# A change to a kernel

A Trainium2 kernel in Tile for eight cores. Each change is traced through the code before it is run; then its result is given, and at the end why.

## The inputs

From the reference program:

~~~python
kernel_name = 'mk_prb_d1_jaxref_r8_b3f696'
~~~

The reference program's inputs, by name, type and shape, before any split over the cores:

~~~text
L0_attn_hidden_states: bfloat16 [16, 512, 128]
L0_attn_Wq: bfloat16 [128, 256]
L0_attn_Wk: bfloat16 [128, 256]
L0_attn_Wv: bfloat16 [128, 128]
L0_attn_Wo: bfloat16 [128, 128]
L0_ffn_gate_w: bfloat16 [8, 128]
L0_ffn_lb_bias: bfloat16 [8]
L0_ffn_expert_gate_w: bfloat16 [8, 64, 128]
L0_ffn_expert_up_w: bfloat16 [8, 64, 128]
L0_ffn_expert_down_w: bfloat16 [8, 128, 64]
L0_ffn_shared_gate_w: bfloat16 [128, 128]
L0_ffn_shared_up_w: bfloat16 [128, 128]
L0_ffn_shared_down_w: bfloat16 [128, 128]
~~~

## The kernel

This version passes the check below.

~~~python
from contextlib import ExitStack
import concourse.bass as bass
import concourse.tile as tile
from concourse import mybir
from concourse.libnrt import PhysicalAddress
from concourse.replica_groups import get_dma_mask_from_physical, logical_to_physical_core_id
F32 = mybir.dt.float32
BF = mybir.dt.bfloat16
AF = mybir.ActivationFunctionType
ALU = mybir.AluOpType
AX = mybir.AxisListType
GROUPS = [list(range(8))]
BIG = 1.0e30
def input_shard_spec():
    return {"L0_attn_hidden_states": (("core_a", "core_b", "hbm"), None, None)}
def kernel(tc, ins, outs):
    nc = tc.nc
    x = ins["L0_attn_hidden_states"]
    out = outs[0]
    with ExitStack() as st:
        cp = st.enter_context(tc.tile_pool(name="const", bufs=1))
        wp = st.enter_context(tc.tile_pool(name="work", bufs=2))
        pp = st.enter_context(tc.tile_pool(name="probs", bufs=4))
        ps = st.enter_context(tc.tile_pool(name="psum", bufs=1, space=bass.MemoryType.PSUM))
        st.enter_context(tc.manual_schedule())
        vec, act = nc.vector.tensor_copy, nc.scalar.copy
        def ra(dt=F32):
            return ps.tile([128, 512 if dt == F32 else 1024], dt, name="ra", tag="ra", bufs=3)
        def accbank(dt=F32):
            return ps.tile([128, 512 if dt == F32 else 1024], dt, name="acc", tag="acc", bufs=1)
        def ms(dt=F32):
            return ps.tile([128, 512 if dt == F32 else 1024], dt, name="ms", tag="ms", bufs=2)
        xs = cp.tile([128, 2, 4, 128], BF, name="xs")
        xv = x.rearrange("b (p i) d -> p b i d", i=4)
        wq = cp.tile([128, 256], BF, name="wq")
        wk = cp.tile([128, 256], BF, name="wk")
        wv = cp.tile([128, 128], BF, name="wv")
        wo = cp.tile([128, 128], BF, name="wo")
        gw = cp.tile([8, 128], BF, name="gw")
        lb = cp.tile([128, 8], BF, name="lb")
        wgn = cp.tile([128, 5, 128], BF, name="wgn")
        wun = cp.tile([128, 5, 128], BF, name="wun")
        wdn = cp.tile([128, 5, 128], BF, name="wdn")
        nc.sync.dma_start(out=xs[:, 0], in_=xv[:, 0])
        nc.scalar.dma_start(out=wk[:], in_=ins["L0_attn_Wk"][:, :])
        nc.sync.dma_start(out=xs[:, 1], in_=xv[:, 1])
        nc.scalar.dma_start(out=wq[:], in_=ins["L0_attn_Wq"][:, :])
        nc.sync.dma_start(out=wv[:], in_=ins["L0_attn_Wv"][:, :])
        kpad = cp.tile([128, 2, 4, 8, 2, 64], BF, name="kpad")
        zt = cp.tile([128, 1024], BF, name="zt")
        def kzero(hf, lo, hi):
            nc.sync.dma_start(out=kpad[:, hf, lo:hi].rearrange("k p j c t -> k p (j c t)"), in_=zt[:].unsqueeze(1).broadcast_to([128, hi - lo, 1024]))
        nc.sync.dma_start(out=gw[:], in_=ins["L0_ffn_gate_w"][:, :])
        nc.sync.dma_start(out=lb[:], in_=ins["L0_ffn_lb_bias"].rearrange("(o e) -> o e", o=1).broadcast_to([128, 8]))
        for t, a, g in ((wgn, "L0_ffn_expert_gate_w", "L0_ffn_shared_gate_w"), (wun, "L0_ffn_expert_up_w", "L0_ffn_shared_up_w")):
            nc.sync.dma_start(out=t[:, 4, :], in_=ins[g][:, :])
            nc.sync.dma_start(out=t[:, 0:4, :], in_=ins[a].rearrange("(c e) i h -> (e i) c h", e=2))
        def late_loads():
            kzero(1, 0, 4)
            nc.sync.dma_start(out=wdn[:, 0:4, :].rearrange("h c (e i) -> h (c e) i", e=2), in_=ins["L0_ffn_expert_down_w"].rearrange("e h i -> h e i"))
            nc.sync.dma_start(out=wdn[:, 4, :], in_=ins["L0_ffn_shared_down_w"][:, :])
            nc.sync.dma_start(out=wo[:], in_=ins["L0_attn_Wo"][:, :])
            kzero(0, 0, 2)
        ident = cp.tile([128, 128], BF, name="ident")
        md = cp.tile([128, 768], BF, name="md")
        c16 = cp.tile([128, 3, 128], BF, name="c16")
        onesf = cp.tile([128, 1], F32, name="onesf")
        sts = cp.tile([128, 16], F32, name="sts")
        onesb = cp.tile([128, 128], BF, name="onesb")
        vs = [cp.tile([128, 3, 8, 18], BF, name=f"vs{b}") for b in range(2)]
        cm = cp.tile([128, 2], F32, name="cm")
        emat = cp.tile([128, 4, 128], BF, name="emat")
        selT = cp.tile([128, 1024], BF, name="selT")
        vb = [cp.tile([128, 8, 8, 18], BF, name=f"vb{b}") for b in range(2)]
        pds = [cp.tile([128, 8, 128], BF, name=f"pd{k}") for k in range(4)]
        mhalf = cp.tile([128, 4], F32, name="mhalf")
        ve = cp.tile([128, 8], F32, name="ve")
        half = cp.tile([1, 2, 128], F32, name="half")
        nc.vector.memset(md[:], 1.0)
        nc.gpsimd.memset(ident[:], 1.0)
        nc.gpsimd.affine_select(out=ident[:], in_=ident[:], pattern=[[-1, 128]], compare_op=ALU.is_equal, fill=0.0, base=0, channel_multiplier=1)
        for c in range(2):
            nc.vector.tensor_reduce(out=cm[:, c:c + 1], in_=ident[:].rearrange("k (p c f) -> k p c f", c=2, f=16)[:, :, c, :], axis=AX.XY, op=ALU.add)
        nc.vector.memset(vb[0][:], 0.0)
        for c in range(2):
            nc.vector.memset(vb[0][64 * c:64 * c + 64, :, :, 9 * c + 8], 1.0)
        nc.gpsimd.memset(zt[:].bitcast(F32), 0.0)
        for lo, w in ((0, 128), (512, 64)):
            for c in range(2):
                sl = md[64 * c:64 * c + 64, lo:lo + 4 * w].rearrange("p (k s) -> p k s", k=4)
                nc.gpsimd.affine_select(out=sl, in_=sl, pattern=[[0, 4], [1, w]], compare_op=ALU.is_ge, fill=0.0, base=0, channel_multiplier=-1)
        nc.gpsimd.memset(mhalf[:], -0.5)
        nc.gpsimd.memset(c16[:, 0, :], 16.0)
        nc.gpsimd.memset(c16[:, 2, 0:64], 0.0)
        nc.gpsimd.tensor_scalar(c16[:, 1, :], md[:, 0:128], 16.0, None, ALU.mult)
        nc.gpsimd.tensor_scalar(c16[:, 2, 64:128], md[:, 512:576], 16.0, None, ALU.mult)
        for k in range(4):
            nc.gpsimd.memset(pds[k][:, 4:8, 0:64], 0.0)
        def late_consts():
            nc.gpsimd.memset(vb[1][:].bitcast(F32), 0.0)
            for c in range(2):
                nc.gpsimd.memset(vb[1][64 * c:64 * c + 64, :, :, 9 * c + 8], 1.0)
        def mk_emat():
            act(emat[:].rearrange("k c (e f) -> k c e f", e=2), ident[:, 0:8].rearrange("k (c e) -> k c e", e=2).unsqueeze(3).broadcast_to([128, 4, 2, 64]))
        def late_consts2():
            nc.gpsimd.memset(selT[:].bitcast(F32), 0.0)
            nc.gpsimd.memset(onesf[:], 1.0)
            nc.gpsimd.memset(half[:], 0.0)
            nc.gpsimd.memset(half[:, 0, 0:64], 1.0)
            nc.gpsimd.memset(half[:, 1, 64:128], 1.0)
        nc.gpsimd.memset(onesb[:], 1.0)
        kzero(0, 2, 4)
        st6 = cp.tile([128, 8, 6], F32, name="st6")
        mv = cp.tile([128, 8, 2], F32, name="mv")
        rstd = cp.tile([128, 8], F32, name="rstd")
        nmr = cp.tile([128, 8], F32, name="nmr")
        xn = cp.tile([128, 8, 128], BF, name="xn")
        xnT = cp.tile([128, 1024], BF, name="xnT")
        xT = cp.tile([128, 1024], BF, name="xT")
        qT = cp.tile([128, 2, 1024], BF, name="qT")
        kT = cp.tile([128, 2, 2, 8, 2, 64], BF, name="kT")
        def kspread(b, ch):
            for pl in range(4):
                if b or ch or pl >= 2:
                    rows = slice(32 * pl, 32 * pl + 32)
                    nc.sync.dma_start(out=kpad[rows, ch, pl], in_=kT[rows, ch, b])
        sd = cp.tile([128, 4], F32, name="sd")
        epst = cp.tile([128, 1], F32, name="epst")
        nc.vector.memset(epst[:], 1e-5)
        nc.scalar.preload_act_table(AF.Sqrt)
        def stats(b):
            for i in range(4 * b, 4 * b + 4):
                nc.vector.bn_stats(out=st6[:, i, :], in_=xs[:, b, i % 4, :])
            for i in range(4 * b, 4 * b + 4):
                nc.vector.bn_aggr(out=mv[:, i, :], in_=st6[:, i, :])
            bs = slice(4 * b, 4 * b + 4)
            if b == 0:
                nc.scalar.activation(sd[:], mv[:, bs, 1], AF.Sqrt, bias=epst[:], scale=1.0)
                nc.scalar.preload_act_table(AF.Silu)
                nc.vector.reciprocal(rstd[:, bs], sd[:])
            else:
                nc.gpsimd.tensor_scalar(ve[:, bs], mv[:, bs, 1], 1e-5, None, ALU.add)
                nc.gpsimd.tensor_tensor(rstd[:, bs], ve[:, bs], mhalf[:], ALU.pow)
        def norm(b):
            bs = slice(4 * b, 4 * b + 4)
            for i in range(4 * b, 4 * b + 4):
                nc.vector.tensor_scalar(xn[:, i, :], xs[:, b, i % 4, :], mv[:, i, 0:1], rstd[:, i:i + 1], ALU.subtract, ALU.mult)
            nc.vector.scalar_tensor_tensor(nmr[:, bs], mv[:, bs, 0], -1.0, rstd[:, bs], ALU.mult, ALU.mult)
        def xnt(b):
            tp = ms(BF)
            for i in range(4):
                nc.tensor.transpose(tp[:, 128 * i:128 * i + 128], xn[:, 4 * b + i, :], ident[:])
            act(xnT[:, 512 * b:512 * b + 512].rearrange("k (p i) -> k p i", i=4), tp[:, 0:512].rearrange("k (i p) -> k p i", i=4))
        def kproj(b, ch, al):
            ts = slice(512 * b, 512 * b + 512)
            kp = [al()]
            nc.tensor.matmul(kp[0][:], wk[:, 128 * ch:128 * ch + 128], xnT[:, ts], start=True, stop=True)
            if b == ch == 0:
                kp.append(al())
                nc.tensor.matmul(kp[1][:], wk[:, 128 * ch:128 * ch + 128], xnT[:, ts], start=True, stop=True)
            kv = [k[:].rearrange("k (j t) -> k j t", j=8) for k in kp]
            nc.vector.tensor_scalar(kT[:, ch, b, :, 0, :], kv[0], cm[:, 0:1], None, ALU.mult)
            if b == ch == 0:
                nc.scalar.activation(kT[:, ch, b, :, 1, :], kv[-1], AF.Copy, scale=cm[:, 1:2])
            else:
                nc.vector.tensor_scalar(kT[:, ch, b, :, 1, :], kv[-1], cm[:, 1:2], None, ALU.mult)
        def qproj(b, ch):
            t0 = 512 * b
            if b == ch == 0:
                for al, eng, lo in ((ra, act, 0), (ms, vec, 256)):
                    qp = al()
                    nc.tensor.matmul(qp[:, 0:256], wq[:, 0:128], xnT[:, lo:lo + 256], start=True, stop=True)
                    eng(qT[:, 0, lo:lo + 256], qp[:, 0:256])
                return
            qp = ms()
            nc.tensor.matmul(qp[:], wq[:, 128 * ch:128 * ch + 128], xnT[:, t0:t0 + 512], start=True, stop=True)
            act(qT[:, ch, t0:t0 + 512], qp[:])
        def vproj(b):
            vp = ms()
            vv = vp[:].rearrange("t (j n) -> t j n", j=8)
            wvv = wv[:].rearrange("k (p c d) -> k p c d", c=2, d=8)
            for j in range(8):
                for c in range(2):
                    nc.tensor.matmul(vv[64 * c:64 * c + 64, j, :], xnT[:, 512 * b + 64 * j:512 * b + 64 * j + 64], wvv[:, :, c, :], start=True, stop=True)
            for c in range(2):
                (act if b else vec)(vb[b][64 * c:64 * c + 64, :, :, 9 * c:9 * c + 8], vp[64 * c:64 * c + 64, :].rearrange("t (j p d) -> t j p d", j=8, p=8))
        def vsum(b):
            for i in range(3):
                nc.gpsimd.tensor_tensor(vs[b][:, i], vb[b][:, 2 * i], vb[b][:, 2 * i + 1], ALU.add)
                if i:
                    nc.gpsimd.tensor_tensor(vs[b][:, i], vs[b][:, i], vs[b][:, i - 1], ALU.add)
        gwT = cp.tile([128, 8], BF, name="gwT")
        lg = cp.tile([128, 8, 8], F32, name="lg")
        t2 = cp.tile([128, 8, 8], F32, name="t2")
        gs = cp.tile([128, 8], F32, name="gs")
        mx = cp.tile([128, 8, 8], F32, name="mx")
        stt = cp.tile([128, 8, 16], F32, name="stt")
        sg = cp.tile([128, 8, 8], F32, name="sg")
        dn = cp.tile([128, 8], F32, name="dn")
        selm = cp.tile([128, 8, 8], BF, name="selm")
        mine = cp.tile([1, 16], F32, name="mine")
        every = cp.tile([1, 8, 16], F32, name="every")
        tot = cp.tile([1, 16], F32, name="tot")
        wm = cp.tile([1, 8], F32, name="wm")
        wmc = cp.tile([128, 4], F32, name="wmc")
        sel = stt[:, :, 8:16]
        def r_g():
            tg = ms(BF)
            nc.tensor.transpose(tg[:, 0:8], gw[:], ident[0:8, 0:8])
            nc.scalar.copy(gwT[:], tg[:, 0:8])
        def r_gs():
            gp = ms()
            nc.tensor.matmul(gp[:, 0:8], onesb[:], gwT[:], start=True, stop=True)
            nc.scalar.copy(gs[:], gp[:, 0:8])
            nc.gpsimd.tensor_tensor(t2[:], gs[:].unsqueeze(1).broadcast_to([128, 8, 8]), nmr[:].unsqueeze(2).broadcast_to([128, 8, 8]), ALU.mult)
            nc.gpsimd.tensor_tensor(t2[:], t2[:], lb[:].unsqueeze(1).broadcast_to([128, 8, 8]), ALU.add)
        def r_x():
            tp = ms(BF)
            for i in range(8):
                nc.tensor.transpose(tp[:, 128 * i:128 * i + 128], xs[:, i // 4, i % 4, :], ident[:])
            nc.vector.tensor_copy(xT[:], tp[:])
        def r_l():
            lp = ms()
            for i in range(8):
                nc.tensor.matmul(lp[:, 8 * i:8 * i + 8], xT[:, 128 * i:128 * i + 128], gwT[:], start=True, stop=True)
            nc.vector.tensor_tensor(lg[:], lp[:, 0:64].rearrange("t (i e) -> t i e", i=8), rstd[:].unsqueeze(2).broadcast_to([128, 8, 8]), ALU.mult)
            nc.gpsimd.tensor_tensor(lg[:], lg[:], t2[:], ALU.add)
        def r_3():
            nc.scalar.activation(sg[:], lg[:], AF.Tanh, scale=0.5)
            for i in range(8):
                nc.vector.max(out=mx[:, i, :], in_=lg[:, i, :])
            nc.vector.tensor_tensor(sel, lg[:], mx[:, :, 1:2].broadcast_to([128, 8, 8]), ALU.is_ge)
            nc.gpsimd.tensor_scalar(selm[:], sel, 1.0, BIG, ALU.subtract, ALU.mult)
            nc.gpsimd.tensor_scalar(sg[:], sg[:], 0.5, 0.5, ALU.mult, ALU.add)
            nc.gpsimd.tensor_tensor(sg[:], sg[:], sel, ALU.mult)
        def r_3b():
            nc.vector.tensor_reduce(out=dn[:], in_=sg[:], axis=AX.X, op=ALU.add)
            nc.vector.tensor_scalar(dn[:], dn[:], 1e-8, None, ALU.add)
            nc.vector.reciprocal(dn[:], dn[:])
            nc.gpsimd.tensor_tensor(stt[:, :, 0:8], sg[:], dn[:].unsqueeze(2).broadcast_to([128, 8, 8]), ALU.mult)
        def r_4():
            tsel = ms(BF)
            for i in range(8):
                nc.tensor.transpose(tsel[0:8, 128 * i:128 * i + 128], selm[:, i, :], ident[:])
            act(selT[0:8, :].rearrange("k (b p i) -> k b p i", b=2, i=4), tsel[0:8, :].rearrange("k (b i p) -> k b p i", b=2, i=4))
        def r_5a():
            nc.vector.tensor_reduce(out=sts[:], in_=stt[:].rearrange("t i f -> t f i"), axis=AX.X, op=ALU.add)
        def r_5b():
            sp = ms()
            nc.tensor.matmul(sp[0:1, 0:16], onesf[:], sts[:], start=True, stop=True)
            nc.vector.tensor_copy(mine[:], sp[0:1, 0:16])
        def r_6a():
            nc.vector.tensor_reduce(out=tot[:], in_=every[:].rearrange("p r f -> p f r"), axis=AX.X, op=ALU.add)
            nc.vector.tensor_scalar(tot[:, 8:16], tot[:, 8:16], 1.0, None, ALU.max)
            nc.vector.reciprocal(tot[:, 8:16], tot[:, 8:16])
            nc.vector.tensor_tensor(wm[:], tot[:, 0:8], tot[:, 8:16], ALU.mult)
        def r_6b():
            wmp = ms()
            wmv = wm[:].rearrange("p (c e) -> p e c", e=2)
            for e in range(2):
                nc.tensor.matmul(wmp[:, 0:4], half[:, e, :], wmv[:, e, :], start=(e == 0), stop=(e == 1))
            nc.vector.tensor_copy(wmc[:], wmp[:, 0:4])
            nc.gpsimd.tensor_tensor(wds[:], wdT[:, 0:4, :], wmc[:].unsqueeze(2).broadcast_to([128, 4, 128]), ALU.mult)
        def bcast(k, dst, src):
            inc = cc.remote_dma_broadcast_einops(dst, src, remote_sem=cc.sems[k], repeat="R p f -> S p R f")
            cc.wait_inc(cc.sems[k], inc, acquire=[dst])
        def router6():
            nc.vector.tensor_reduce(out=tot[:], in_=every[:].rearrange("p r f -> p f r"), axis=AX.X, op=ALU.add)
            nc.vector.tensor_scalar(tot[:, 8:16], tot[:, 8:16], 1.0, None, ALU.max)
            nc.vector.reciprocal(tot[:, 8:16], tot[:, 8:16])
            nc.vector.tensor_tensor(wm[:], tot[:, 0:8], tot[:, 8:16], ALU.mult)
            wmp = ms()
            wmv = wm[:].rearrange("p (c e) -> p e c", e=2)
            for e in range(2):
                nc.tensor.matmul(wmp[:, 0:4], half[:, e, :], wmv[:, e, :], start=(e == 0), stop=(e == 1))
            nc.vector.tensor_copy(wmc[:], wmp[:, 0:4])
            nc.gpsimd.tensor_tensor(wds[:], wdT[:, 0:4, :], wmc[:].unsqueeze(2).broadcast_to([128, 4, 128]), ALU.mult)
        wgT = cp.tile([128, 5, 128], BF, name="wgT")
        wuT = cp.tile([128, 5, 128], BF, name="wuT")
        wdT = cp.tile([128, 5, 128], BF, name="wdT")
        wds = cp.tile([128, 4, 128], BF, name="wds")
        hT = cp.tile([128, 5, 1024], BF, name="hT")
        def wtr(d, src, eng, al=None):
            tw = (al or ms)(BF)
            for c in range(5):
                nc.tensor.transpose(tw[:, 128 * c:128 * c + 128], src[:, c, :], ident[:])
            eng(d[:].rearrange("p c f -> p (c f)"), tw[:, 0:640])
        def ffn(b, c, al=None):
            al = al or ms
            ts = slice(512 * b, 512 * b + 512)
            g = al()
            nc.tensor.matmul(g[:], wgT[:, c, :], xnT[:, ts], start=True, stop=(c == 4))
            if c < 4:
                nc.tensor.matmul(g[:], emat[:, c, :], selT[:, ts], start=False, stop=True)
            u = al()
            nc.tensor.matmul(u[:], wuT[:, c, :], xnT[:, ts], start=True, stop=True)
            sl = wp.tile([128, 512], BF, name="sl")
            nc.scalar.activation(sl[:], g[:], AF.Silu)
            nc.vector.tensor_tensor(hT[:, c, ts], u[:], sl[:], ALU.mult)
        ob = [cp.tile([128, 512], BF, name=f"ob{b}") for b in range(2)]
        allb = [cp.tile([128, 8, 512], BF, name=f"allb{b}") for b in range(2)]
        ats = [cp.tile([128, 4, 128], BF, name=f"at{b}") for b in range(2)]
        prs = {}
        accs = {}
        def scores(n):
            b, hf, pl = n // 8, n // 4 % 2, n % 4
            t0 = 512 * b
            rows = slice(32 * pl, 32 * pl + 32)
            r = [ra(), ra(), ra()]
            d = ps.tile([128, 1024], F32, name="rd", tag="rd", bufs=1)
            pr = pp.tile([128, 3, 512], BF, name="pr")
            y = pp.tile([128, 768], BF, name="y")
            pd = pds[n % 4]
            def mm(o, j, a, e):
                if n < 2:
                    k_, q_ = kT[rows, hf, b, j], qT[rows, hf, t0 + a:t0 + e]
                else:
                    k_, q_ = kpad[:, hf, pl, j], qT[:, hf, t0 + a:t0 + e]
                nc.tensor.matmul(o, k_.rearrange("k c t -> k (c t)"), q_, start=True, stop=True, skip_group_check=True)
            def off(k):
                if k < 2:
                    mm(r[k][:, 0:384], k, 128, 512)
                    mm(r[k][:, 384:512], k + 4, 384, 512)
                else:
                    mm(r[2][:, 0:256], 2, 256, 512)
                    mm(r[2][:, 256:512], 3, 256, 512)
                nc.scalar.activation(pr[:, k, :], r[k][:], AF.Square, bias=4.0, scale=1.0)
            off(0)
            for j in range(8):
                if j % 2 == 0:
                    mm(d[:, 64 * j:64 * j + 128], j, 64 * j, 64 * j + 128)
                else:
                    mm(d[:, 512 + 32 * (j - 1):512 + 32 * (j - 1) + 64], j, 64 * j, 64 * j + 64)
            nc.vector.scalar_tensor_tensor(y[:], d[:, 0:768], 4.0, md[:], ALU.add, ALU.mult)
            off(1)
            off(2)
            ye = y[:, 0:512].rearrange("p (k s) -> p k s", k=4)
            yo = y[:, 512:768].rearrange("p (k s) -> p k s", k=4)
            fast = n >= 14 or n in (0, 1, 2, 4, 6, 10)
            (nc.vector if fast else nc.gpsimd).tensor_tensor(pd[:, 0:4, :], ye, ye, ALU.mult)
            (nc.vector if n >= 14 else nc.gpsimd).tensor_tensor(pd[:, 4:8, 64:128], yo, yo, ALU.mult)
            prs[n] = (pr, pd)
        def av(n):
            b, hf, pl = n // 8, n // 4 % 2, n % 4
            if pl == 0:
                acc = accs[b, hf] = accbank()[:, 0:288].rearrange("t (i p n) -> t i p n", i=4, p=4)
                first = True
                for i in range(4):
                    if b or hf:
                        terms = [(0, vs[b][:, i - 1])] if i else []
                    else:
                        terms = [(0, vb[b][:, j]) for j in range(2 * i)]
                    terms += [(1, vb[b][:, 2 * i]), (2, vb[b][:, 2 * i + 1])]
                    for k, v in terms:
                        nc.tensor.matmul(acc[:, i].rearrange("t p n -> t (p n)"), c16[:, k, :], v[:, 4 * hf:4 * hf + 4, :].rearrange("t p n -> t (p n)"), start=first, stop=False, skip_group_check=True)
                        first = False
            acc = accs[b, hf]
            pr, pd = prs.pop(n)
            def blk(j, i):
                if j // 2 == i:
                    return pd[:, 4 * (j % 2) + j // 2, :]
                if j < 2:
                    return pr[:, j, 128 * (i - 1):128 * i]
                if j < 4:
                    return pr[:, 2, 256 * (j - 2) + 128 * (i - 2):256 * (j - 2) + 128 * (i - 1)]
                return pr[:, j - 4, 384:512]
            for i in range(4):
                for j in range(2 * i + 2):
                    nc.tensor.matmul(acc[:, i, pl, :], blk(j, i), vb[b][:, j, 4 * hf + pl, :], start=False, stop=(j == 2 * i + 1), skip_group_check=True)
            if pl == 3:
                src = acc
                if n < 15:
                    src = wp.tile([128, 4, 4, 18], F32, name="accs")
                    act(src[:], acc)
                def normalize():
                    rc = wp.tile([128, 4, 8], F32, name="rc")
                    av_ = src[:].rearrange("t i p (c n) -> t i (p c) n", c=2)
                    nc.vector.tensor_scalar(rc[:], av_[:, :, :, 8], 32e-9, None, ALU.add)
                    nc.vector.reciprocal(rc[:], rc[:])
                    nc.vector.tensor_tensor(
                        ats[b][:, :, 64 * hf:64 * hf + 64].rearrange("t i (q d) -> t i q d", d=8), av_[:, :, :, 0:8],
                        rc[:].unsqueeze(3).broadcast_to([128, 4, 8, 8]), ALU.mult)
                later.append(normalize)
        later = []
        fin = {}
        def fin_t(b):
            tp = ms(BF)
            for i in range(4):
                nc.tensor.transpose(tp[:, 128 * i:128 * i + 128], ats[b][:, i, :], ident[:])
            aT = fin[b, "a"] = wp.tile([128, 512], BF, name="aT")
            nc.vector.tensor_copy(aT[:], tp[:, 0:512])
        def fin_d(b, cs=(4, 0, 1, 2, 3)):
            first = (b, "o") not in fin
            if first:
                fin[b, "o"] = ms()
            op = fin[b, "o"]
            for c in cs:
                w = wds[:, c, :] if c < 4 else wdT[:, 4, :]
                for i in range(4):
                    nc.tensor.matmul(op[:, 128 * i:128 * i + 128], hT[:, c, 512 * b + i:512 * b + 512:4], w, start=first, stop=False, skip_group_check=True)
                    first = False
        def fin_o(b):
            op, aT = fin[b, "o"], fin[b, "a"]
            for i in range(4):
                nc.tensor.matmul(op[:, 128 * i:128 * i + 128], aT[:, i:512:4], wo[:], start=False, stop=True, skip_group_check=True)
            nc.vector.tensor_tensor(ob[b][:], op[:], xs[:, b].rearrange("p i d -> p (i d)"), ALU.add)
        def ship(b):
            ov = out.rearrange("(r b) (p i) d -> p b r (i d)", b=2, i=4)[:, b]
            for arm in tc.SwitchCoreId([mybir.EngineType.Pool, mybir.EngineType.SP], n=128):
                rank = arm.logical % 8
                home = logical_to_physical_core_id(arm.logical - rank, arm.node_id_4)
                if rank:
                    dst = PhysicalAddress.from_phys(home, node_id=arm.node_id_4)
                    cc.remote_dma(allb[b][:, rank, :], ob[b][:], remote_sem=cc.sems[1 + b], pid=dst.pnc, routing_id=dst.rid, dma_engine_mask=get_dma_mask_from_physical(arm.pa.phys, home))
                else:
                    total = sum(bin(get_dma_mask_from_physical(logical_to_physical_core_id(arm.logical + r, arm.node_id_4), home)).count("1") for r in range(1, 8))
                    nc.sync.dma_start(out=ov[:, 0], in_=ob[b][:])
                    cc.wait_inc(cc.sems[1 + b], total, acquire=[allb[b][:]])
                    nc.sync.dma_start(out=ov[:, 1:8], in_=allb[b][:, 1:8])
        cc = st.enter_context(tc.collective(replica_groups=GROUPS, shared_outs=[every[:], allb[0][:], allb[1][:]], sems=3))
        wu = ms()
        for _ in range(36):
            nc.tensor.matmul(wu[:, 0:128], ident[:], ident[:], start=True, stop=True)
        stats(0)
        norm(0)
        stats(1)
        xnt(0)
        kproj(0, 0, ra)
        qproj(0, 0)
        kspread(0, 0)
        late_loads()
        r_x()
        r_g()
        norm(1)
        wtr(wgT, wgn, act, accbank)
        late_consts()
        late_consts2()
        fill = {
            0: [r_gs, lambda: vproj(0)],
            1: [lambda: kproj(0, 1, ms), lambda: kspread(0, 1), lambda: qproj(0, 1)],
            2: [r_l, lambda: xnt(1), None, lambda: wtr(wuT, wun, act)],
            3: [r_3, lambda: kproj(1, 0, ms), lambda: kspread(1, 0), mk_emat],
            4: [lambda: qproj(1, 0), lambda: vsum(0), lambda: vproj(1)],
            5: [lambda: wtr(wdT, wdn, act), r_3b, None, lambda: ffn(0, 4)],
            6: [lambda: vsum(1), r_4, r_5a],
            7: [r_5b, None, lambda: ffn(0, 0)],
            8: [lambda: kproj(1, 1, ms), lambda: kspread(1, 1), lambda: qproj(1, 1), lambda: bcast(0, every[:], mine[:])],
            9: [None, lambda: ffn(0, 1)],
            10: [None, lambda: ffn(0, 2)],
            11: [r_6a, None, lambda: ffn(0, 3)],
            12: [r_6b, None, lambda: ffn(1, 4)],
            13: [lambda: fin_t(0), lambda: fin_d(0), lambda: fin_o(0)],
            14: [None, lambda: ffn(1, 0)],
            15: [lambda: ship(0), None, lambda: ffn(1, 1)],
            16: [lambda: ffn(1, 2, ra), None, lambda: ffn(1, 3, ra), lambda: fin_d(1, (4, 0, 1))],
            17: [None, lambda: fin_d(1, (2, 3))],
        }
        for n in range(18):
            if n < 16:
                scores(n)
            while later:
                later.pop()()
            f = fill.get(n, [])
            h = f.index(None) if None in f else len(f)
            for g in f[:h]:
                g()
            if n >= 2:
                av(n - 2)
            for g in f[h + 1:]:
                g()
        later.pop()()
        fin_t(1)
        fin_o(1)
        ship(1)
~~~

## The check

Each version is built for the chip and then run in the instruction-level simulator with its race detector on. The run must end, and the outputs must be finite and agree with the reference within bounds. A version can fail by a data race, a semaphore race, a deadlock, NaN or inf, wrong values, a read of memory that it has not written, or a refusal by the build. The simulator fills memory that was never written with NaN and refuses most reads of bytes that still belong to an earlier tile. Tile gives a tile its slot at its first write; tiles of one tag take their slots in the order in which the code first writes them, while other ready work may be reordered; a deadlock over slots is found when the kernel is built.

## Change 1, to the kernel above

~~~diff
--- before.py
+++ after.py
@@ -20,16 +20,18 @@
     with ExitStack() as st:
         cp = st.enter_context(tc.tile_pool(name="const", bufs=1))
         wp = st.enter_context(tc.tile_pool(name="work", bufs=2))
-        pp = st.enter_context(tc.tile_pool(name="probs", bufs=4))
+        pp = st.enter_context(tc.tile_pool(name="probs", bufs=3))
         ps = st.enter_context(tc.tile_pool(name="psum", bufs=1, space=bass.MemoryType.PSUM))
         st.enter_context(tc.manual_schedule())
         vec, act = nc.vector.tensor_copy, nc.scalar.copy
-        def ra(dt=F32):
-            return ps.tile([128, 512 if dt == F32 else 1024], dt, name="ra", tag="ra", bufs=3)
+        def un():
+            return ps.tile([128, 1024], F32, name="un", tag="un", bufs=3)
         def accbank(dt=F32):
             return ps.tile([128, 512 if dt == F32 else 1024], dt, name="acc", tag="acc", bufs=1)
         def ms(dt=F32):
-            return ps.tile([128, 512 if dt == F32 else 1024], dt, name="ms", tag="ms", bufs=2)
+            return ps.tile([128, 512 if dt == F32 else 1024], dt, name="ms", tag="ms", bufs=1)
+        def big(dt=F32):
+            return ps.tile([128, 1024 if dt == F32 else 2048], dt, name="un", tag="un", bufs=3)
         xs = cp.tile([128, 2, 4, 128], BF, name="xs")
         xv = x.rearrange("b (p i) d -> p b i d", i=4)
         wq = cp.tile([128, 256], BF, name="wq")
@@ -46,21 +48,21 @@
         nc.sync.dma_start(out=xs[:, 1], in_=xv[:, 1])
         nc.scalar.dma_start(out=wq[:], in_=ins["L0_attn_Wq"][:, :])
         nc.sync.dma_start(out=wv[:], in_=ins["L0_attn_Wv"][:, :])
-        kpad = cp.tile([128, 2, 4, 8, 2, 64], BF, name="kpad")
+        kpad = cp.tile([128, 2, 2, 8, 2, 64], BF, name="kpad")
         zt = cp.tile([128, 1024], BF, name="zt")
-        def kzero(hf, lo, hi):
-            nc.sync.dma_start(out=kpad[:, hf, lo:hi].rearrange("k p j c t -> k p (j c t)"), in_=zt[:].unsqueeze(1).broadcast_to([128, hi - lo, 1024]))
+        def kzero(hf):
+            nc.sync.dma_start(out=kpad[:, hf].rearrange("k p j c t -> k p (j c t)"), in_=zt[:].unsqueeze(1).broadcast_to([128, 2, 1024]))
         nc.sync.dma_start(out=gw[:], in_=ins["L0_ffn_gate_w"][:, :])
         nc.sync.dma_start(out=lb[:], in_=ins["L0_ffn_lb_bias"].rearrange("(o e) -> o e", o=1).broadcast_to([128, 8]))
         for t, a, g in ((wgn, "L0_ffn_expert_gate_w", "L0_ffn_shared_gate_w"), (wun, "L0_ffn_expert_up_w", "L0_ffn_shared_up_w")):
             nc.sync.dma_start(out=t[:, 4, :], in_=ins[g][:, :])
             nc.sync.dma_start(out=t[:, 0:4, :], in_=ins[a].rearrange("(c e) i h -> (e i) c h", e=2))
         def late_loads():
-            kzero(1, 0, 4)
+            kzero(1)
             nc.sync.dma_start(out=wdn[:, 0:4, :].rearrange("h c (e i) -> h (c e) i", e=2), in_=ins["L0_ffn_expert_down_w"].rearrange("e h i -> h e i"))
             nc.sync.dma_start(out=wdn[:, 4, :], in_=ins["L0_ffn_shared_down_w"][:, :])
             nc.sync.dma_start(out=wo[:], in_=ins["L0_attn_Wo"][:, :])
-            kzero(0, 0, 2)
+            kzero(0)
         ident = cp.tile([128, 128], BF, name="ident")
         md = cp.tile([128, 768], BF, name="md")
         c16 = cp.tile([128, 3, 128], BF, name="c16")
@@ -72,7 +74,7 @@
         emat = cp.tile([128, 4, 128], BF, name="emat")
         selT = cp.tile([128, 1024], BF, name="selT")
         vb = [cp.tile([128, 8, 8, 18], BF, name=f"vb{b}") for b in range(2)]
-        pds = [cp.tile([128, 8, 128], BF, name=f"pd{k}") for k in range(4)]
+        pds = [cp.tile([128, 2, 8, 128], BF, name=f"pd{k}") for k in range(3)]
         mhalf = cp.tile([128, 4], F32, name="mhalf")
         ve = cp.tile([128, 8], F32, name="ve")
         half = cp.tile([1, 2, 128], F32, name="half")
@@ -94,8 +96,8 @@
         nc.gpsimd.memset(c16[:, 2, 0:64], 0.0)
         nc.gpsimd.tensor_scalar(c16[:, 1, :], md[:, 0:128], 16.0, None, ALU.mult)
         nc.gpsimd.tensor_scalar(c16[:, 2, 64:128], md[:, 512:576], 16.0, None, ALU.mult)
-        for k in range(4):
-            nc.gpsimd.memset(pds[k][:, 4:8, 0:64], 0.0)
+        for k in range(3):
+            nc.gpsimd.memset(pds[k][:, :, 4:8, 0:64], 0.0)
         def late_consts():
             nc.gpsimd.memset(vb[1][:].bitcast(F32), 0.0)
             for c in range(2):
@@ -109,7 +111,6 @@
             nc.gpsimd.memset(half[:, 0, 0:64], 1.0)
             nc.gpsimd.memset(half[:, 1, 64:128], 1.0)
         nc.gpsimd.memset(onesb[:], 1.0)
-        kzero(0, 2, 4)
         st6 = cp.tile([128, 8, 6], F32, name="st6")
         mv = cp.tile([128, 8, 2], F32, name="mv")
         rstd = cp.tile([128, 8], F32, name="rstd")
@@ -121,9 +122,8 @@
         kT = cp.tile([128, 2, 2, 8, 2, 64], BF, name="kT")
         def kspread(b, ch):
             for pl in range(4):
-                if b or ch or pl >= 2:
-                    rows = slice(32 * pl, 32 * pl + 32)
-                    nc.sync.dma_start(out=kpad[rows, ch, pl], in_=kT[rows, ch, b])
+                rows = slice(32 * pl, 32 * pl + 32)
+                nc.sync.dma_start(out=kpad[rows, ch, pl % 2], in_=kT[rows, ch, b])
         sd = cp.tile([128, 4], F32, name="sd")
         epst = cp.tile([128, 1], F32, name="epst")
         nc.vector.memset(epst[:], 1e-5)
@@ -147,37 +147,27 @@
                 nc.vector.tensor_scalar(xn[:, i, :], xs[:, b, i % 4, :], mv[:, i, 0:1], rstd[:, i:i + 1], ALU.subtract, ALU.mult)
             nc.vector.scalar_tensor_tensor(nmr[:, bs], mv[:, bs, 0], -1.0, rstd[:, bs], ALU.mult, ALU.mult)
         def xnt(b):
-            tp = ms(BF)
+            tp = big(BF)
             for i in range(4):
                 nc.tensor.transpose(tp[:, 128 * i:128 * i + 128], xn[:, 4 * b + i, :], ident[:])
             act(xnT[:, 512 * b:512 * b + 512].rearrange("k (p i) -> k p i", i=4), tp[:, 0:512].rearrange("k (i p) -> k p i", i=4))
-        def kproj(b, ch, al):
+        def kproj(b, ch):
             ts = slice(512 * b, 512 * b + 512)
-            kp = [al()]
-            nc.tensor.matmul(kp[0][:], wk[:, 128 * ch:128 * ch + 128], xnT[:, ts], start=True, stop=True)
-            if b == ch == 0:
-                kp.append(al())
-                nc.tensor.matmul(kp[1][:], wk[:, 128 * ch:128 * ch + 128], xnT[:, ts], start=True, stop=True)
-            kv = [k[:].rearrange("k (j t) -> k j t", j=8) for k in kp]
-            nc.vector.tensor_scalar(kT[:, ch, b, :, 0, :], kv[0], cm[:, 0:1], None, ALU.mult)
-            if b == ch == 0:
-                nc.scalar.activation(kT[:, ch, b, :, 1, :], kv[-1], AF.Copy, scale=cm[:, 1:2])
-            else:
-                nc.vector.tensor_scalar(kT[:, ch, b, :, 1, :], kv[-1], cm[:, 1:2], None, ALU.mult)
+            kp = big()
+            for h in range(2):
+                nc.tensor.matmul(kp[:, 512 * h:512 * h + 512], wk[:, 128 * ch:128 * ch + 128], xnT[:, ts], start=True, stop=True)
+            kv = kp[:].rearrange("k (h j t) -> k h j t", h=2, j=8)
+            nc.vector.tensor_scalar(kT[:, ch, b, :, 0, :], kv[:, 0], cm[:, 0:1], None, ALU.mult)
+            nc.scalar.activation(kT[:, ch, b, :, 1, :], kv[:, 1], AF.Copy, scale=cm[:, 1:2])
         def qproj(b, ch):
             t0 = 512 * b
-            if b == ch == 0:
-                for al, eng, lo in ((ra, act, 0), (ms, vec, 256)):
-                    qp = al()
-                    nc.tensor.matmul(qp[:, 0:256], wq[:, 0:128], xnT[:, lo:lo + 256], start=True, stop=True)
-                    eng(qT[:, 0, lo:lo + 256], qp[:, 0:256])
-                return
-            qp = ms()
-            nc.tensor.matmul(qp[:], wq[:, 128 * ch:128 * ch + 128], xnT[:, t0:t0 + 512], start=True, stop=True)
-            act(qT[:, ch, t0:t0 + 512], qp[:])
+            qp = big()
+            for eng, lo in ((act, 0), (vec, 256)):
+                nc.tensor.matmul(qp[:, 2 * lo:2 * lo + 256], wq[:, 128 * ch:128 * ch + 128], xnT[:, t0 + lo:t0 + lo + 256], start=True, stop=True)
+                eng(qT[:, ch, t0 + lo:t0 + lo + 256], qp[:, 2 * lo:2 * lo + 256])
         def vproj(b):
-            vp = ms()
-            vv = vp[:].rearrange("t (j n) -> t j n", j=8)
+            vp = big()[:, 0:512]
+            vv = vp.rearrange("t (j n) -> t j n", j=8)
             wvv = wv[:].rearrange("k (p c d) -> k p c d", c=2, d=8)
             for j in range(8):
                 for c in range(2):
@@ -215,10 +205,10 @@
             nc.gpsimd.tensor_tensor(t2[:], gs[:].unsqueeze(1).broadcast_to([128, 8, 8]), nmr[:].unsqueeze(2).broadcast_to([128, 8, 8]), ALU.mult)
             nc.gpsimd.tensor_tensor(t2[:], t2[:], lb[:].unsqueeze(1).broadcast_to([128, 8, 8]), ALU.add)
         def r_x():
-            tp = ms(BF)
+            tp = big(BF)
             for i in range(8):
                 nc.tensor.transpose(tp[:, 128 * i:128 * i + 128], xs[:, i // 4, i % 4, :], ident[:])
-            nc.vector.tensor_copy(xT[:], tp[:])
+            nc.vector.tensor_copy(xT[:], tp[:, 0:1024])
         def r_l():
             lp = ms()
             for i in range(8):
@@ -264,85 +254,82 @@
         def bcast(k, dst, src):
             inc = cc.remote_dma_broadcast_einops(dst, src, remote_sem=cc.sems[k], repeat="R p f -> S p R f")
             cc.wait_inc(cc.sems[k], inc, acquire=[dst])
-        def router6():
-            nc.vector.tensor_reduce(out=tot[:], in_=every[:].rearrange("p r f -> p f r"), axis=AX.X, op=ALU.add)
-            nc.vector.tensor_scalar(tot[:, 8:16], tot[:, 8:16], 1.0, None, ALU.max)
-            nc.vector.reciprocal(tot[:, 8:16], tot[:, 8:16])
-            nc.vector.tensor_tensor(wm[:], tot[:, 0:8], tot[:, 8:16], ALU.mult)
-            wmp = ms()
-            wmv = wm[:].rearrange("p (c e) -> p e c", e=2)
-            for e in range(2):
-                nc.tensor.matmul(wmp[:, 0:4], half[:, e, :], wmv[:, e, :], start=(e == 0), stop=(e == 1))
-            nc.vector.tensor_copy(wmc[:], wmp[:, 0:4])
-            nc.gpsimd.tensor_tensor(wds[:], wdT[:, 0:4, :], wmc[:].unsqueeze(2).broadcast_to([128, 4, 128]), ALU.mult)
         wgT = cp.tile([128, 5, 128], BF, name="wgT")
         wuT = cp.tile([128, 5, 128], BF, name="wuT")
         wdT = cp.tile([128, 5, 128], BF, name="wdT")
         wds = cp.tile([128, 4, 128], BF, name="wds")
         hT = cp.tile([128, 5, 1024], BF, name="hT")
         def wtr(d, src, eng, al=None):
-            tw = (al or ms)(BF)
+            tw = (al or big)(BF)
             for c in range(5):
                 nc.tensor.transpose(tw[:, 128 * c:128 * c + 128], src[:, c, :], ident[:])
             eng(d[:].rearrange("p c f -> p (c f)"), tw[:, 0:640])
-        def ffn(b, c, al=None):
-            al = al or ms
+        def ffn(b, c):
             ts = slice(512 * b, 512 * b + 512)
-            g = al()
-            nc.tensor.matmul(g[:], wgT[:, c, :], xnT[:, ts], start=True, stop=(c == 4))
+            gu = un()
+            g, u = gu[:, 0:512], gu[:, 512:1024]
+            nc.tensor.matmul(g, wgT[:, c, :], xnT[:, ts], start=True, stop=(c == 4))
             if c < 4:
-                nc.tensor.matmul(g[:], emat[:, c, :], selT[:, ts], start=False, stop=True)
-            u = al()
-            nc.tensor.matmul(u[:], wuT[:, c, :], xnT[:, ts], start=True, stop=True)
+                nc.tensor.matmul(g, emat[:, c, :], selT[:, ts], start=False, stop=True)
+            nc.tensor.matmul(u, wuT[:, c, :], xnT[:, ts], start=True, stop=True)
             sl = wp.tile([128, 512], BF, name="sl")
-            nc.scalar.activation(sl[:], g[:], AF.Silu)
-            nc.vector.tensor_tensor(hT[:, c, ts], u[:], sl[:], ALU.mult)
+            nc.scalar.activation(sl[:], g, AF.Silu)
+            nc.vector.tensor_tensor(hT[:, c, ts], u, sl[:], ALU.mult)
         ob = [cp.tile([128, 512], BF, name=f"ob{b}") for b in range(2)]
         allb = [cp.tile([128, 8, 512], BF, name=f"allb{b}") for b in range(2)]
         ats = [cp.tile([128, 4, 128], BF, name=f"at{b}") for b in range(2)]
         prs = {}
         accs = {}
-        def scores(n):
-            b, hf, pl = n // 8, n // 4 % 2, n % 4
+        pend = {}
+        def mm(o, m, z, j, a, e):
+            b, hf, par = m // 4, m // 2 % 2, m % 2
             t0 = 512 * b
-            rows = slice(32 * pl, 32 * pl + 32)
-            r = [ra(), ra(), ra()]
-            d = ps.tile([128, 1024], F32, name="rd", tag="rd", bufs=1)
-            pr = pp.tile([128, 3, 512], BF, name="pr")
-            y = pp.tile([128, 768], BF, name="y")
-            pd = pds[n % 4]
-            def mm(o, j, a, e):
-                if n < 2:
-                    k_, q_ = kT[rows, hf, b, j], qT[rows, hf, t0 + a:t0 + e]
-                else:
-                    k_, q_ = kpad[:, hf, pl, j], qT[:, hf, t0 + a:t0 + e]
-                nc.tensor.matmul(o, k_.rearrange("k c t -> k (c t)"), q_, start=True, stop=True, skip_group_check=True)
-            def off(k):
-                if k < 2:
-                    mm(r[k][:, 0:384], k, 128, 512)
-                    mm(r[k][:, 384:512], k + 4, 384, 512)
-                else:
-                    mm(r[2][:, 0:256], 2, 256, 512)
-                    mm(r[2][:, 256:512], 3, 256, 512)
-                nc.scalar.activation(pr[:, k, :], r[k][:], AF.Square, bias=4.0, scale=1.0)
-            off(0)
-            for j in range(8):
-                if j % 2 == 0:
-                    mm(d[:, 64 * j:64 * j + 128], j, 64 * j, 64 * j + 128)
-                else:
-                    mm(d[:, 512 + 32 * (j - 1):512 + 32 * (j - 1) + 64], j, 64 * j, 64 * j + 64)
-            nc.vector.scalar_tensor_tensor(y[:], d[:, 0:768], 4.0, md[:], ALU.add, ALU.mult)
-            off(1)
-            off(2)
-            ye = y[:, 0:512].rearrange("p (k s) -> p k s", k=4)
-            yo = y[:, 512:768].rearrange("p (k s) -> p k s", k=4)
-            fast = n >= 14 or n in (0, 1, 2, 4, 6, 10)
-            (nc.vector if fast else nc.gpsimd).tensor_tensor(pd[:, 0:4, :], ye, ye, ALU.mult)
-            (nc.vector if n >= 14 else nc.gpsimd).tensor_tensor(pd[:, 4:8, 64:128], yo, yo, ALU.mult)
-            prs[n] = (pr, pd)
-        def av(n):
-            b, hf, pl = n // 8, n // 4 % 2, n % 4
-            if pl == 0:
+            if m < 2:
+                rows = slice(64 * z + 32 * par, 64 * z + 32 * par + 32)
+                k_ = kT[rows, hf, b, j]
+            else:
+                rows = slice(64 * z, 64 * z + 64)
+                k_ = kpad[rows, hf, par, j]
+            nc.tensor.matmul(o, k_.rearrange("k c t -> k (c t)"), qT[rows, hf, t0 + a:t0 + e], start=True, stop=True, skip_group_check=True)
+        def rr(m, k):
+            r = un()[:].rearrange("p (z s) -> p z s", z=2)
+            if k < 2:
+                parts = ((0, 384, k, 128, 512), (384, 512, k + 4, 384, 512))
+            else:
+                parts = ((0, 256, 2, 256, 512), (256, 512, 3, 256, 512))
+            for lo, hi, j, a, e in parts:
+                for z in range(2):
+                    mm(r[:, z, lo:hi], m, z, j, a, e)
+            if k == 0:
+                prs[m] = pp.tile([128, 3, 2, 512], BF, name="pr"), pds[m % 3]
+            nc.scalar.activation(prs[m][0][:, k], r, AF.Square, bias=4.0, scale=1.0)
+        def diag(m):
+            ev = un()[:].rearrange("p (z s) -> p z s", z=2)
+            od = ms()[:].rearrange("p (z s) -> p z s", z=2)
+            for q in range(4):
+                for z in range(2):
+                    mm(ev[:, z, 128 * q:128 * q + 128], m, z, 2 * q, 128 * q, 128 * q + 128)
+                    mm(od[:, 1 - z, 64 * q:64 * q + 64], m, 1 - z, 2 * q + 1, 128 * q + 64, 128 * q + 128)
+            y = pp.tile([128, 2, 512], BF, name="y")
+            nc.vector.scalar_tensor_tensor(y[:], ev, 4.0, md[:, 0:512].unsqueeze(1).broadcast_to([128, 2, 512]), ALU.add, ALU.mult)
+            pd = pds[m % 3]
+            yv = y[:].rearrange("p z (k s) -> p z k s", k=4)
+            if m in (0, 1, 7):
+                nc.vector.tensor_tensor(pd[:, 0, 0:4, :], yv[:, 0], yv[:, 0], ALU.mult)
+                nc.gpsimd.tensor_tensor(pd[:, 1, 0:4, :], yv[:, 1], yv[:, 1], ALU.mult)
+            else:
+                nc.gpsimd.tensor_tensor(pd[:, :, 0:4, :], yv, yv, ALU.mult)
+            pend[m] = od
+        def odd(m):
+            od = pend.pop(m)
+            yo = pp.tile([128, 2, 256], BF, name="yo")
+            nc.vector.scalar_tensor_tensor(yo[:], od, 4.0, md[:, 512:768].unsqueeze(1).broadcast_to([128, 2, 256]), ALU.add, ALU.mult)
+            yv = yo[:].rearrange("p z (k s) -> p z k s", k=4)
+            (nc.vector if m == 7 else nc.gpsimd).tensor_tensor(pds[m % 3][:, :, 4:8, 64:128], yv, yv, ALU.mult)
+        def av(m, z):
+            b, hf, par = m // 4, m // 2 % 2, m % 2
+            pl = 2 * z + par
+            if par == 0 and z == 0:
                 acc = accs[b, hf] = accbank()[:, 0:288].rearrange("t (i p n) -> t i p n", i=4, p=4)
                 first = True
                 for i in range(4):
@@ -355,21 +342,21 @@
                         nc.tensor.matmul(acc[:, i].rearrange("t p n -> t (p n)"), c16[:, k, :], v[:, 4 * hf:4 * hf + 4, :].rearrange("t p n -> t (p n)"), start=first, stop=False, skip_group_check=True)
                         first = False
             acc = accs[b, hf]
-            pr, pd = prs.pop(n)
+            pr, pd = prs[m]
             def blk(j, i):
                 if j // 2 == i:
-                    return pd[:, 4 * (j % 2) + j // 2, :]
+                    return pd[:, z, 4 * (j % 2) + j // 2, :]
                 if j < 2:
-                    return pr[:, j, 128 * (i - 1):128 * i]
+                    return pr[:, j, z, 128 * (i - 1):128 * i]
                 if j < 4:
-                    return pr[:, 2, 256 * (j - 2) + 128 * (i - 2):256 * (j - 2) + 128 * (i - 1)]
-                return pr[:, j - 4, 384:512]
+                    return pr[:, 2, z, 256 * (j - 2) + 128 * (i - 2):256 * (j - 2) + 128 * (i - 1)]
+                return pr[:, j - 4, z, 384:512]
             for i in range(4):
                 for j in range(2 * i + 2):
                     nc.tensor.matmul(acc[:, i, pl, :], blk(j, i), vb[b][:, j, 4 * hf + pl, :], start=False, stop=(j == 2 * i + 1), skip_group_check=True)
-            if pl == 3:
+            if par == 1 and z == 1:
                 src = acc
-                if n < 15:
+                if m < 7:
                     src = wp.tile([128, 4, 4, 18], F32, name="accs")
                     act(src[:], acc)
                 def normalize():
@@ -384,7 +371,7 @@
         later = []
         fin = {}
         def fin_t(b):
-            tp = ms(BF)
+            tp = big(BF)
             for i in range(4):
                 nc.tensor.transpose(tp[:, 128 * i:128 * i + 128], ats[b][:, i, :], ident[:])
             aT = fin[b, "a"] = wp.tile([128, 512], BF, name="aT")
@@ -418,16 +405,15 @@
                     cc.wait_inc(cc.sems[1 + b], total, acquire=[allb[b][:]])
                     nc.sync.dma_start(out=ov[:, 1:8], in_=allb[b][:, 1:8])
         cc = st.enter_context(tc.collective(replica_groups=GROUPS, shared_outs=[every[:], allb[0][:], allb[1][:]], sems=3))
-        wu = ms()
+        wu = accbank()
         for _ in range(36):
             nc.tensor.matmul(wu[:, 0:128], ident[:], ident[:], start=True, stop=True)
         stats(0)
         norm(0)
         stats(1)
         xnt(0)
-        kproj(0, 0, ra)
+        kproj(0, 0)
         qproj(0, 0)
-        kspread(0, 0)
         late_loads()
         r_x()
         r_g()
@@ -435,39 +421,41 @@
         wtr(wgT, wgn, act, accbank)
         late_consts()
         late_consts2()
+        N_ = []
         fill = {
-            0: [r_gs, lambda: vproj(0)],
-            1: [lambda: kproj(0, 1, ms), lambda: kspread(0, 1), lambda: qproj(0, 1)],
-            2: [r_l, lambda: xnt(1), None, lambda: wtr(wuT, wun, act)],
-            3: [r_3, lambda: kproj(1, 0, ms), lambda: kspread(1, 0), mk_emat],
-            4: [lambda: qproj(1, 0), lambda: vsum(0), lambda: vproj(1)],
-            5: [lambda: wtr(wdT, wdn, act), r_3b, None, lambda: ffn(0, 4)],
-            6: [lambda: vsum(1), r_4, r_5a],
-            7: [r_5b, None, lambda: ffn(0, 0)],
-            8: [lambda: kproj(1, 1, ms), lambda: kspread(1, 1), lambda: qproj(1, 1), lambda: bcast(0, every[:], mine[:])],
-            9: [None, lambda: ffn(0, 1)],
-            10: [None, lambda: ffn(0, 2)],
-            11: [r_6a, None, lambda: ffn(0, 3)],
-            12: [r_6b, None, lambda: ffn(1, 4)],
-            13: [lambda: fin_t(0), lambda: fin_d(0), lambda: fin_o(0)],
-            14: [None, lambda: ffn(1, 0)],
-            15: [lambda: ship(0), None, lambda: ffn(1, 1)],
-            16: [lambda: ffn(1, 2, ra), None, lambda: ffn(1, 3, ra), lambda: fin_d(1, (4, 0, 1))],
-            17: [None, lambda: fin_d(1, (2, 3))],
+            0: ([lambda: vproj(0)], [r_gs], [lambda: kproj(0, 1), lambda: kspread(0, 1), lambda: qproj(0, 1)], []),
+            1: ([lambda: xnt(1)], [r_l], [r_3, lambda: wtr(wuT, wun, act)], [mk_emat]),
+            2: ([lambda: kproj(1, 0), lambda: kspread(1, 0), lambda: qproj(1, 0)], [lambda: vsum(0)], [r_3b, lambda: ffn(0, 4)], [lambda: vproj(1)]),
+            3: ([lambda: wtr(wdT, wdn, act)], [r_4, r_5a, lambda: vsum(1)], [lambda: ffn(0, 0)], [r_5b]),
+            4: ([lambda: kproj(1, 1), lambda: kspread(1, 1), lambda: qproj(1, 1)], [lambda: bcast(0, every[:], mine[:])], [lambda: ffn(0, 1)], [lambda: ffn(0, 2)]),
+            5: ([lambda: ffn(0, 3)], [], [lambda: ffn(1, 4)], [r_6a, r_6b]),
+            6: ([lambda: ffn(1, 0)], [lambda: fin_t(0)], [lambda: ffn(1, 1)], [lambda: fin_d(0), lambda: fin_o(0)]),
+            7: ([lambda: ffn(1, 2)], [lambda: ship(0)], [lambda: ffn(1, 3)], []),
         }
-        for n in range(18):
-            if n < 16:
-                scores(n)
+        for m in range(8):
+            f1, mid, f2, end = fill[m]
+            rr(m, 0)
+            diag(m)
+            for g in f1:
+                g()
+            odd(m)
+            rr(m, 1)
             while later:
                 later.pop()()
-            f = fill.get(n, [])
-            h = f.index(None) if None in f else len(f)
-            for g in f[:h]:
+            for g in mid:
                 g()
-            if n >= 2:
-                av(n - 2)
-            for g in f[h + 1:]:
+            if m:
+                av(m - 1, 0)
+            rr(m, 2)
+            for g in f2:
                 g()
+            if m:
+                av(m - 1, 1)
+            for g in end:
+                g()
+        fin_d(1)
+        av(7, 0)
+        av(7, 1)
         later.pop()()
         fin_t(1)
         fin_o(1)
~~~

### Trace

1. Diff in order.
- `probs` has 3 buffers. PSUM tag `ra` gives way to `un` ([128,1024] F32, bufs=3), `big` shares that tag, `ms` drops to 1 buffer, and tag `rd` goes.
- `kpad` has 2 planes instead of 4; `kzero`/`kspread` follow, and `kspread(0, 0)` is removed.
- `pds` becomes three [128,2,8,128] tiles with matching memsets.
- `xnt`, `kproj`, `qproj`, `vproj`, `r_x`, `wtr`, `fin_t` and `ffn` move to `big`/`un`.
- `router6` is deleted.
- `scores` becomes `mm`, `rr`, `diag`, `odd`, handling two head groups (z=0,1) per step; `av(m, z)` is re-indexed.
- `wu` uses `accbank`; the fill table and loop have 8 steps.

2. PSUM space. `un`: 4 KiB is 2 banks, times 3 is 6. `acc` 1, `ms` 1. The total is 8 of 8 banks. `big(BF)` is 2048×2 = 4 KiB, the same size. It fits exactly.

3. SBUF. `kpad` 16384→8192 B, `pds` 8192→12288, `pr` 12288→18432, `y` 6144→6144, `yo` adds 3072. Net growth is 5120 B per partition; the large tiles (`allb` 16 KiB, `hT` 10 KiB, `kT` 8 KiB and the rest) leave the pool far below 208 KiB.

4. Can the single `ms` slot deadlock? `od` is first written in `diag(m)` and last read in `odd(m)`; between them only `f1` runs: vproj, xnt, kproj/qproj, wtr, then `ffn` for m=5,6,7. All of these take `un`. `r_gs`, `r_l`, `r_4`, `r_5b` and `r_6b` each write and evacuate at once, outside that window. `fin_d(0)` holds `ms` until `fin_o(0)`, the next call. `fin_d(1)` holds it over `av(7, .)` and `fin_t(1)`, which use `acc` and `un`. Every new writer follows the old reader in code order.

5. The `un` tag: each taker issues its evacuation before another needs that slot (`rr` by ACT, `diag` by VectorE, `ffn` by both). No tile is held over three later ones. `acc`: `wu`, then `wtr(wgT)`, then `av(0, 0)` at m=1; acc(0,0) is copied by `act(src[:], acc)` in `av(1, 1)` at m=2, before `av(2, 0)` at m=3. The last group stays in PSUM and nothing follows in that tag. No cycle.

6. Is `kpad` right with two planes? Plane par gets rows 32·par (pl=par) and 64+32·par (pl=par+2). For m=2, z=1, rows 64–127 of plane 0 hold head group 2 in rows 64–95 and zeros in 96–127, from `kzero(1)`. The product with `qT[64:128]` is that head group's alone. m=0,1 read `kT` directly, for instance m=1, z=1: rows 96–127, a legal row position by the Trainium skill's TensorE page. So `kspread(0, 0)` had no remaining reader.

7. When is `kpad` written? Half 1: `kzero(1)`, `kspread(0, 1)` at m=0, read at m=2,3; `kspread(1, 1)` at m=4, read at m=6,7. Half 0: `kzero(0)`, `kspread(1, 0)` at m=2, read at m=4,5. Writers precede readers and Tile tracks the overlaps.

8. Do matmuls of different row tiles meet in one bank? In `rr`, z=0 uses rows 0–63 (or a strip of them) and bank 0 of `un`; z=1 uses the upper rows and bank 1. `ev` splits alike. `od` differs: `ms()` is one bank, and `od[:, 0]` and `od[:, 1]` both lie in it, columns 0–255 and 256–511. The skill's PSUM page warns that two row tiles writing one bank × quadrant collide, and Tile gives two TensorE instructions queue order only.

9. The order for q=0: ev0(low rows), od1(high), ev1(high), od0(low); q=1: ev0(low), od1(high), ev1, od0. Between od1 and od0 stands ev1 on od1's own rows, 128 columns against od's 64; between od0 and the next od1 stands ev0 on od0's rows. The skill's TensorE page has matmuls starting and ending in program order, and concurrency for differing row groups. ev1 streams through od1's rows after od1, and od0 starts no earlier than ev1, hence behind od1's stream. At q=3 the last od0 has only `odd` or a full-row matmul after it. The `1 - z` indexing thus separates the two streams. A detector demanding a semaphore here would still object; that remains the residual risk.

10. Score indices. ev: j=2q, columns 128q to 128q+128, the old even diagonal. od: j=2q+1, columns 128q+64 to 128q+128, stored at 64q, matching the old 512+32(j−1) offset. `md[:, 512:768]` broadcasts over z. `blk` adds z to each slice, and `pl = 2 * z + par` matches rows 64z+32par. The off-diagonal slices are unchanged.

11. Slots of `pr` and `pd`: m and m−1 are live together out of 3. `pd` is written whole: 0:4 in `diag`, 4:8 columns 64:128 in `odd`, and columns 0:64 by the opening memset. m=7 uses pd[1], last read by `av(4, .)` at m=5.

12. Projections. `kproj` writes columns 0–511 and 512–1023, one bank each; VectorE reads the first and ACT the second. `qproj` writes 0–255 and 512–767, again separate banks. `ffn` puts g and u in separate banks, so `first_mm` of u leaves g's bits alone. GpSimd operands are all SBUF.

13. Sources of moved reads. `ffn(0, 4)` at m=2 has wuT from m=1; `ffn(0, 0)` at m=3 has `r_4` and `mk_emat`; `av(2, 0)` at m=3 has `vsum(0)` from m=2; `av(4, 0)` at m=5 has `vsum(1)` from m=3; `r_6b` at m=5 has wdT from m=3. `fin_t(0)` at m=6 follows the normalise of `av(3, 1)`, popped at m=5. `fin_d(1)` has all five chunks by m=7. One normalise remains for the final `later.pop()()`.

14. Semaphores: `bcast`, `ship(0)` and `ship(1)` keep distinct `cc.sems` and their waits; only their places shift, identically on each core.

15. Space, slots, indices and sources close. The riskiest new access is the shared `od` bank across two row tiles, closed by the `mm(od[:, 1 - z, ...], m, 1 - z, ...)` interleave. The forecast is a pass, with a bank conflict there as the main alternative.

Verdict before the run: it passes the check (chance of passing: 69 in 100).

### Result

The version failed with a data race.

~~~text
concourse.bass_interp.WorkerRaceCondition: Worker process crashed during simulation: 1 (exit code 1), 2 (exit code 1), 3 (exit code 1), 4 (exit code 1), 5 (exit code 1), 6 (exit code 1), 7 (exit code 1), 8 (exit code 1)
Worker 1 raised bass_rust.PsumBankConflict: PSUM bank conflict (core 0): PE WRITE(ms_338) and the earlier PE WRITE(ms_338) both use PSUM bank 7, partitions 0-31, and nothing orders them: the earlier instruction is PE instruction #128 and engine PE is only synchronized with PE instructions through #106. PSUM collision: two Tensor Engine matmuls from different row tiles (stationary operands at SBUF partitions 64 and 0, tiling mode 32x128) write the same PSUM bank quadrant (partitions 0-127 and 0-127) without ordering. The PE array runs different row tiles of one tiling mode concurrently; on trn2 [cut]
Prior Instruction I-340 :  PE Matmult wait:S[Activation_88]>=5 out=[dt.float32@ms_338_set+256:[[512, 128], [1, 64]]] in=[dt.bfloat16@qT_179_set+131136:[[2048, 32], [1, 64]], dt.bfloat16@kT_180_set+262272:[[4096, 32], [1, 128]]] start_tensor_calc=True stop_tensor_calc=True tile_size=(32, 128) tile_position=(64, 0) ldweights=False  layer=timed_kernel
Current Instruction I-342 :  PE Matmult out=[dt.float32@ms_338_set:[[512, 128], [1, 64]]] in=[dt.bfloat16@qT_179_set+64:[[2048, 32], [1, 64]], dt.bfloat16@kT_180_set+128:[[4096, 32], [1, 128]]] start_tensor_calc=True stop_tensor_calc=True tile_size=(32, 128) tile_position=(0, 0) ldweights=False  layer=timed_kernel
Prior Instruction Traceback:
File "kernel.py", line 438, in kernel
diag(m)
File "kernel.py", line 312, in diag
mm(od[:, 1 - z, 64 * q:64 * q + 64], m, 1 - z, 2 * q + 1, 128 * q + 64, 128 * q + 128)
File "kernel.py", line 293, in mm
nc.tensor.matmul(o, k_.rearrange("k c t -> k (c t)"), qT[rows, hf, t0 + a:t0 +
~~~

## Trying a fix

Step 8 names the fault and step 9 wrongly dismisses it. Prior I-340 is `od[:, 1]` at `ms_338_set+256`, row tile 64; current I-342 is `od[:, 0]`, row tile 0. Queue order does not separate them in bank 7. Each z needs its own bank, which a two-bank `un` tile supplies.

~~~diff
--- before.py
+++ after.py
@@ -306,5 +306,5 @@
         def diag(m):
             ev = un()[:].rearrange("p (z s) -> p z s", z=2)
-            od = ms()[:].rearrange("p (z s) -> p z s", z=2)
+            od = un()[:].rearrange("p (z s) -> p z s", z=2)[:, :, 0:256]
             for q in range(4):
                 for z in range(2):
~~~

With z stepping 512 columns, row tiles 0 and 64 write different banks, for every m. PSUM stays at 8 banks. The new risk is `un`: `od` holds one of three slots until `odd`, while `f1` takes at most two (m=2 and m=4), which reuse the slots of `rr(m, 0)` and `ev`. `rr(m, 1)` comes after `odd`, so no slot cycle appears. A second fault hidden by the first remains possible. Chance of passing: 86 in 100.

The patched version passed the check.

The run confirms that the race is gone and no slot deadlock appears; the patched version was not run on a chip. The patch cures the fault by giving each z its own bank. It gives up `od`'s place outside `un`: one of three slots is held until `odd`. The forecast's "row tiles 0 and 64 [...] for every m" is false for m=1, whose tiles start at rows 32 and 96; they are separated too.

## Why change 1 failed

The rule is the one step 8 takes from the PSUM page: matmuls of different row tiles of one tiling mode must not write one bank and quadrant unordered, and queue order is not that ordering. Before the change `scores(n)` handled one plane `pl`, so all its writes to `rd` came from one row tile, and the VectorE read stood before that tag's next tile.

A chip may be harmed too: the page measures such collisions as error 1004 from four fp32 columns per matmul, and these write 64. Whether this interleaving overlaps in time was not run.

The trace in hindsight. Step 8 found the shared bank and the rule. Step 9 then closed it: "The `1 - z` indexing thus separates the two streams." It took one matmul on od1's rows, issued between od1 and od0, for a separation. That is an argument about stream timing, which nothing measured and which the check does not count as ordering. Starting and ending in program order does not stop overlap: the TensorE page shows matmuls of different row tiles starting about 4 ns apart and running together.

Step 9 even wrote that a detector "would still object", yet step 15 called the access closed. The same reasoning that step 8 applied to `rr` and `ev`, one bank for each z, was what `od` needed, and the patched version applies it. Steps 2 and 3, on space, hold.

To carry over. When matmuls of one tiling mode with stationary operands at different start partitions are packed into one PSUM tile, work out the bank of each row tile's output. If two share a bank and quadrant, a matmul on one of those row tiles, placed between them in PE queue order, is no ordering; giving each row tile its own bank cures it, and so does a semaphore wait or an explicit drain between them.
